# First version of a fused conv, gate, projection and full-softmax-attention block in raw Bass, with five hand-synchronised engine programs

A Trainium2 kernel in raw Bass, reviewed for correctness before it was run.

## The reference

~~~python
import numpy as np
import jax
import jax.numpy as jnp
def _softmax(x, axis=-1):
    return jax.nn.softmax(x, axis=axis)
def _gelu(x):
    return jax.nn.gelu(x, approximate=True)
def _silu(x):
    return jax.nn.silu(x)
def _sigmoid(x):
    return jax.nn.sigmoid(x)
def _layernorm(x, axis=-1, eps=1e-5):
    m = jnp.mean(x, axis=axis, keepdims=True)
    v = jnp.var(x, axis=axis, keepdims=True)
    return (x - m) / jnp.sqrt(v + eps)
def _scatter_add(tgt, idx, src, axis=0):
    return tgt.at[idx].add(src)
def _segment_sum(src, seg, n):
    return jax.ops.segment_sum(src, seg, n)
kernel_name = 'mk_conv_seq_d1_conv_nchw64_aabca4'
def setup_inputs(seed: int = 0):
    np.random.seed(seed)
    _w = jnp.asarray
    def _rec_inputs():
        import jax
        import jax.numpy as jnp
        _gk = jax.random.key(seed)
        x = -0.0009438 + 1 * jax.random.normal(jax.random.fold_in(_gk, 1), (2, 64, 96, 96), jnp.float32)
        return x
    x = _rec_inputs()
    def _L0_conv_setup():
        import jax, jax.numpy as jnp
        import numpy as np
        from jax import lax
        EPS = 1e-05
        def group_norm1(x, g, b):
            mu = jnp.mean(x, axis=(1, 2, 3), keepdims=True)
            var = jnp.var(x, axis=(1, 2, 3), keepdims=True)
            xn = (x - mu) * lax.rsqrt(var + EPS)
            return xn * g[None, :, None, None] + b[None, :, None, None]
        def dwconv(x, w, b):
            C = x.shape[1]
            k = w.shape[-1]
            p = k // 2
            out = lax.conv_general_dilated(x, w, (1, 1), [(p, p), (p, p)], dimension_numbers=('NCHW', 'OIHW', 'NCHW'), feature_group_count=C)
            return out + b[None, :, None, None]
        def conv1x1(x, w, b):
            return jnp.einsum('oc,bchw->bohw', w, x) + b[None, :, None, None]
        key = jax.random.key(seed)
        ks = jax.random.split(key, 10)
        B, C, H, W = (2, 64, 96, 96)
        s = 0.05
        return {'x': jax.random.normal(ks[0], (B, C, H, W), jnp.float32), 'n1_g': jnp.ones((C,), jnp.float32), 'n1_b': jnp.zeros((C,), jnp.float32), 'w3': jax.random.normal(ks[1], (C, 1, 3, 3), jnp.float32) * s, 'b3': jnp.zeros((C,), jnp.float32), 'w5': jax.random.normal(ks[2], (C, 1, 5, 5), jnp.float32) * s, 'b5': jnp.zeros((C,), jnp.float32), 'w7': jax.random.normal(ks[3], (C, 1, 7, 7), jnp.float32) * s, 'b7': jnp.zeros((C,), jnp.float32), 'gate_w': jax.random.normal(ks[4], (C, C), jnp.float32) * s, 'gate_b': jnp.zeros((C,), jnp.float32), 'proj_w': jax.random.normal(ks[5], (C, C), jnp.float32) * s, 'proj_b': jnp.zeros((C,), jnp.float32), 'n2_g': jnp.ones((C,), jnp.float32), 'n2_b': jnp.zeros((C,), jnp.float32), 'q_w': jax.random.normal(ks[6], (C, C), jnp.float32) * s, 'q_b': jnp.zeros((C,), jnp.float32), 'k_w': jax.random.normal(ks[7], (C, C), jnp.float32) * s, 'k_b': jnp.zeros((C,), jnp.float32), 'v_w': jax.random.normal(ks[8], (C, C), jnp.float32) * s, 'v_b': jnp.zeros((C,), jnp.float32)}
    _L0_conv_all = _L0_conv_setup()
    _L0_conv_in = {k: v for k, v in _L0_conv_all.items() if k in ('n1_g', 'n1_b', 'w3', 'b3', 'w5', 'b5', 'w7', 'b7', 'gate_w', 'gate_b', 'proj_w', 'proj_b', 'n2_g', 'n2_b', 'q_w', 'q_b', 'k_w', 'k_b', 'v_w', 'v_b', )}
    del _L0_conv_all
    return {
        "x": x,
        "L0_conv_n1_g": _L0_conv_in["n1_g"],
        "L0_conv_n1_b": _L0_conv_in["n1_b"],
        "L0_conv_w3": _L0_conv_in["w3"],
        "L0_conv_b3": _L0_conv_in["b3"],
        "L0_conv_w5": _L0_conv_in["w5"],
        "L0_conv_b5": _L0_conv_in["b5"],
        "L0_conv_w7": _L0_conv_in["w7"],
        "L0_conv_b7": _L0_conv_in["b7"],
        "L0_conv_gate_w": _L0_conv_in["gate_w"],
        "L0_conv_gate_b": _L0_conv_in["gate_b"],
        "L0_conv_proj_w": _L0_conv_in["proj_w"],
        "L0_conv_proj_b": _L0_conv_in["proj_b"],
        "L0_conv_n2_g": _L0_conv_in["n2_g"],
        "L0_conv_n2_b": _L0_conv_in["n2_b"],
        "L0_conv_q_w": _L0_conv_in["q_w"],
        "L0_conv_q_b": _L0_conv_in["q_b"],
        "L0_conv_k_w": _L0_conv_in["k_w"],
        "L0_conv_k_b": _L0_conv_in["k_b"],
        "L0_conv_v_w": _L0_conv_in["v_w"],
        "L0_conv_v_b": _L0_conv_in["v_b"],
    }
def reference(x, L0_conv_n1_g, L0_conv_n1_b, L0_conv_w3, L0_conv_b3, L0_conv_w5, L0_conv_b5, L0_conv_w7, L0_conv_b7, L0_conv_gate_w, L0_conv_gate_b, L0_conv_proj_w, L0_conv_proj_b, L0_conv_n2_g, L0_conv_n2_b, L0_conv_q_w, L0_conv_q_b, L0_conv_k_w, L0_conv_k_b, L0_conv_v_w, L0_conv_v_b):
    import jax
    import jax.numpy as jnp
    def _L0_conv_ref(x, n1_g, n1_b, w3, b3, w5, b5, w7, b7, gate_w, gate_b, proj_w, proj_b, n2_g, n2_b, q_w, q_b, k_w, k_b, v_w, v_b):
        import jax, jax.numpy as jnp
        import numpy as np
        from jax import lax
        EPS = 1e-05
        def group_norm1(x, g, b):
            mu = jnp.mean(x, axis=(1, 2, 3), keepdims=True)
            var = jnp.var(x, axis=(1, 2, 3), keepdims=True)
            xn = (x - mu) * lax.rsqrt(var + EPS)
            return xn * g[None, :, None, None] + b[None, :, None, None]
        def dwconv(x, w, b):
            C = x.shape[1]
            k = w.shape[-1]
            p = k // 2
            out = lax.conv_general_dilated(x, w, (1, 1), [(p, p), (p, p)], dimension_numbers=('NCHW', 'OIHW', 'NCHW'), feature_group_count=C)
            return out + b[None, :, None, None]
        def conv1x1(x, w, b):
            return jnp.einsum('oc,bchw->bohw', w, x) + b[None, :, None, None]
        B, C, H, W = x.shape
        h = group_norm1(x, n1_g, n1_b)
        f = dwconv(h, w3, b3) + dwconv(h, w5, b5) + dwconv(h, w7, b7)
        g = jax.nn.sigmoid(conv1x1(f, gate_w, gate_b))
        x = x + conv1x1(f * g, proj_w, proj_b)
        h = group_norm1(x, n2_g, n2_b)
        N = H * W
        q = conv1x1(h, q_w, q_b).reshape(B, C, N).transpose(0, 2, 1)
        k = conv1x1(h, k_w, k_b).reshape(B, C, N)
        v = conv1x1(h, v_w, v_b).reshape(B, C, N).transpose(0, 2, 1)
        scale = C ** (-0.5)
        attn = jax.nn.softmax(jnp.einsum('bnc,bcm->bnm', q, k) * scale, axis=-1)
        out = jnp.einsum('bnm,bmc->bnc', attn, v)
        out = out.transpose(0, 2, 1).reshape(B, C, H, W)
        return x + out
    def _gn(v, G=32, eps=1e-5):
        B_, C_, H_, W_ = v.shape
        g = v.reshape(B_, G, C_ // G, H_, W_)
        m = jnp.mean(g, axis=(2, 3, 4), keepdims=True)
        s = jnp.var(g, axis=(2, 3, 4), keepdims=True)
        return ((g - m) / jnp.sqrt(s + eps)).reshape(v.shape)
    def _ln_c(v, eps=1e-6):
        m = jnp.mean(v, axis=1, keepdims=True)
        s = jnp.var(v, axis=1, keepdims=True)
        return (v - m) / jnp.sqrt(s + eps)
    def _ln_t(v, eps=1e-5):
        m = jnp.mean(v, axis=-1, keepdims=True)
        s = jnp.var(v, axis=-1, keepdims=True)
        return (v - m) / jnp.sqrt(s + eps)
    def _to_tokens(v):
        B_, C_, H_, W_ = v.shape
        return v.reshape(B_, C_, H_ * W_).transpose(0, 2, 1)
    def _from_tokens(t, like):
        B_, C_, H_, W_ = like.shape
        return t.transpose(0, 2, 1).reshape(B_, C_, H_, W_)
    x = _L0_conv_ref(x, L0_conv_n1_g, L0_conv_n1_b, L0_conv_w3, L0_conv_b3, L0_conv_w5, L0_conv_b5, L0_conv_w7, L0_conv_b7, L0_conv_gate_w, L0_conv_gate_b, L0_conv_proj_w, L0_conv_proj_b, L0_conv_n2_g, L0_conv_n2_b, L0_conv_q_w, L0_conv_q_b, L0_conv_k_w, L0_conv_k_b, L0_conv_v_w, L0_conv_v_b)
    return x
_drawn_inputs = setup_inputs
def setup_inputs(seed=0):
    import zlib
    import numpy as np
    out = dict(_drawn_inputs(seed))
    spreads = {'L0_conv_n1_g': (1.0, 0.6),
     'L0_conv_n1_b': (0.0, 0.8),
     'L0_conv_b3': (0.0, 0.365),
     'L0_conv_b5': (0.0, 0.359),
     'L0_conv_b7': (0.0, 0.417),
     'L0_conv_gate_b': (0.0, 0.8),
     'L0_conv_proj_b': (0.0, 0.1),
     'L0_conv_n2_g': (1.0, 0.6),
     'L0_conv_n2_b': (0.0, 0.1),
     'L0_conv_q_b': (0.0, 0.8),
     'L0_conv_k_b': (0.0, 0.8),
     'L0_conv_v_b': (0.0, 0.1)}
    factors = {'L0_conv_gate_w': 6.101, 'L0_conv_q_w': 5.974, 'L0_conv_k_w': 5.855}
    for name, (base, spread) in spreads.items():
        noise = np.random.default_rng([zlib.crc32(name.encode()), seed]).standard_normal(out[name].shape)
        drawn = base * np.exp(spread * noise) if base else spread * noise
        out[name] = jnp.asarray(drawn.astype(out[name].dtype))
    for name, factor in factors.items():
        out[name] = (out[name] * factor).astype(out[name].dtype)
    return out
~~~

## The kernel

A first version; none has passed the check yet.

The kernel keeps one image on chip, its upper and lower halves stacked on partitions 0-63 and 64-127. It runs group norm, the merged 7x7 depthwise convolution (30 taps on VectorE, 19 as diagonal matmuls), the gate and the projection, then attention over 9216 tokens in 18 query blocks of 512. Scores use split fp16 operands with the negated row maximum folded into the second matmul. ScalarE takes the exponentials, TensorE weighs V, GpSimd and VectorE build the row sums, and each block's finish is delayed into the tail of the next block. All ordering is by cumulative semaphores, with one extra step after the last block.

~~~python
from contextlib import ExitStack
import numpy as np
import concourse.bass as bass
from concourse import mybir
F32 = mybir.dt.float32
F16 = mybir.dt.float16
ALU = mybir.AluOpType
ACT = mybir.ActivationFunctionType
AX = mybir.AxisListType
RMAX = bass.bass_isa.ReduceOp.max
B, C, H, W = 2, 64, 96, 96
P = 128
N = H * W
HR = H // 2
NHALF = HR * W
PAD = 3
XR = HR + 2 * PAD
HW_ = W + 2 * PAD
EPS = 1e-5
CH = 512
NCH = NHALF // CH
NBLK = N // CH
NPAIR = N // (2 * P)
NQT = CH // P
NMX = NQT * NBLK
GP = 4
NG = NPAIR // GP
NSLOT = 4
MX_OF = [2, 2, 2, 3, 2, 2, 2, 3]
TAPS = 49
DVE_TAPS = 30
PE_TAPS = TAPS - DVE_TAPS
CROWS = 4
CCH = HR // CROWS
QK_TOP = 2.0 ** 14
ONE = 2.0 ** 14
M_ROW = 1.0 / (ONE * 64)
def program(nc, x, n1_g, n1_b, w3, b3, w5, b5, w7, b7, gate_w, gate_b, proj_w, proj_b,
            n2_g, n2_b, q_w, q_b, k_w, k_b, v_w, v_b, out):
    with ExitStack() as ctx:
        def sb(name, shape, dt=F32):
            return ctx.enter_context(nc.sbuf_tensor(name, shape, dt))
        def sem(name):
            return ctx.enter_context(nc.semaphore(name))
        def flat(t):
            return t.rearrange("p a b -> p (a b)")
        x1_dram = nc.dram_tensor("x1_scratch", (B, C, N), F32, kind="Internal").ap()
        ident = sb("ident", [P, P])
        ident16 = sb("ident16", [P, P], F16)
        zero16 = sb("zero16", [P, P], F16)
        ones = sb("ones", [P, P])
        prm = sb("prm", [P, 12])
        G1, B1, G2, B2, B3, B5, B7, GB, PB, QB, KB, VB = range(12)
        w3s = sb("w3s", [P, 9])
        w5s = sb("w5s", [P, 25])
        wc = sb("wc", [P, TAPS])
        bsum = sb("bsum", [P, 1])
        wT = sb("wT", [P, 7, P])
        WG, WP, WV, WQ, WK = 0, 1, 2, 3, 5
        wstat = sb("wstat", [P, 4])
        wmax = sb("wmax", [P, 4])
        xs = sb("xs", [P, XR, W])
        hp = sb("hp", [P, XR, HW_])
        f = sb("f", [P, NHALF])
        x1 = sb("x1", [P, NHALF])
        bn = sb("bn", [P, NCH, 6])
        mv = sb("mv", [P, 2])
        tot = sb("tot", [P, 2])
        dev = sb("dev", [P, 2])
        var = sb("var", [P, 3])
        aff = sb("aff", [P, 4])
        bnd = sb("bnd", [P, 8])
        Q1 = sb("Q1", [P, N], F16)
        Q2 = sb("Q2", [P, N], F16)
        K1 = sb("K1", [P, N], F16)
        K2 = sb("K2", [P, N], F16)
        vst = sb("vst", [P, 2, 2 * GP, C])
        E = sb("E", [P, NSLOT, 2, CH])
        mxp = sb("mxp", [P, NQT, NBLK])
        m4 = sb("m4", [P, NQT])
        negm = sb("negm", [P, NQT, P], F16)
        accA = sb("accA", [P, 2, CH])
        accB = sb("accB", [P, 2, CH])
        accS = sb("accS", [P, CH])
        odd = sb("odd", [C, CH])
        rec = sb("rec", [C, CH])
        xst = sb("xst", [C, 2, CH])
        ot = sb("ot", [C, 2, CH])
        V = x1[:].rearrange("p (h t c) -> p h t c", h=2, c=C)
        T = E[:, 0:2, :, :].rearrange("p a b c -> p (a b) c")
        gs = E[:, 2, :, :]
        wnat = flat(E[:, 3, :, :])[:, 0:7 * P].rearrange("p (a b) -> p a b", a=7)
        diag = Q1[:, 0:2 * PE_TAPS * P].bitcast(F32).rearrange("p (a b) -> p a b", b=P)
        ps = ctx.enter_context(nc.psum_tensor("ps", [P, 8, CH], F32))
        S_BANK, MX_BANK, ACC_BANK = 0, 4, 6
        x_in = flat(xs[:, PAD:PAD + HR, :])
        par_in = sem("par_in")
        x_ready = sem("x_ready")
        const_ready = sem("const_ready")
        pool_step = sem("pool_step")
        dve_step = sem("dve_step")
        wc_ready = sem("wc_ready")
        diag_ready = sem("diag_ready")
        wt_ps = sem("wt_ps")
        wt_ready = sem("wt_ready")
        wmax_ready = sem("wmax_ready")
        wstat_ready = sem("wstat_ready")
        bn_done = sem("bn_done")
        m4_done = sem("m4_done")
        norm_done = sem("norm_done")
        st_in = sem("st_in")
        st_ps = sem("st_ps")
        var_ready = sem("var_ready")
        root_ready = sem("root_ready")
        aff_ready = sem("aff_ready")
        hp_act = sem("hp_act")
        hp_dve = sem("hp_dve")
        cps_ready = sem("cps_ready")
        cps_out = sem("cps_out")
        f_ready = sem("f_ready")
        gate_ready = sem("gate_ready")
        sig_ready = sem("sig_ready")
        fg_ready = sem("fg_ready")
        proj_ready = sem("proj_ready")
        x1_ready = sem("x1_ready")
        x1_stored = sem("x1_stored")
        h_ready = sem("h_ready")
        hmax_ready = sem("hmax_ready")
        hmax_all = sem("hmax_all")
        scale_ready = sem("scale_ready")
        qk_ps = sem("qk_ps")
        t_ready = sem("t_ready")
        half_ready = sem("half_ready")
        t_used = sem("t_used")
        k2_ready = sem("k2_ready")
        v_ps = sem("v_ps")
        v_out = sem("v_out")
        mx_ready = sem("mx_ready")
        mx_free = sem("mx_free")
        nm_ready = sem("nm_ready")
        mb_ready = sem("mb_ready")
        m_ready = sem("m_ready")
        s_ready = sem("s_ready")
        e_ready = sem("e_ready")
        pv_free = sem("pv_free")
        adda_free = sem("adda_free")
        addb_free = sem("addb_free")
        vst_ready = [sem("vst_ready0"), sem("vst_ready1")]
        zero_a = sem("zero_a")
        zero_b = sem("zero_b")
        sum_ready = sem("sum_ready")
        rs_ready = sem("rs_ready")
        rs_used = sem("rs_used")
        odd_ready = sem("odd_ready")
        pv_out = sem("pv_out")
        xst_ready = [sem("xst_ready0"), sem("xst_ready1")]
        o_ready = sem("o_ready")
        o_stored = [sem("o_stored0"), sem("o_stored1")]
        PER_HALF = [(n1_g, G1), (n1_b, B1), (n2_g, G2), (n2_b, B2), (b3, B3), (b5, B5), (b7, B7),
                    (gate_b, GB), (proj_b, PB), (q_b, QB), (k_b, KB), (v_b, VB)]
        TAP_LOADS = [(w3, w3s), (w5, w5s), (w7, wc)]
        MAT_LOADS = [(gate_w, WG, 0, 0), (gate_w, WG, 1, 1), (proj_w, WP, 0, 0), (proj_w, WP, 1, 1),
                     (v_w, WV, 0, 0), (v_w, WV, 1, 1)]
        MAT_LOADS += [(w, i + h, dup, h) for w, i in ((q_w, WQ), (k_w, WK)) for h in (0, 1) for dup in (0, 1)]
        N_PAR = 2 * len(PER_HALF) + 2 * len(TAP_LOADS) + len(MAT_LOADS)
        def taps(t):
            dy, dx = divmod(t, 7)
            return dy, dx
        def window(t, r0, rows):
            dy, dx = taps(t)
            return hp[:, r0 + dy:r0 + dy + rows, dx:dx + W]
        def blk(b, j):
            return NBLK * b + j
        def pair0(b, j):
            return NPAIR * blk(b, j)
        block = ctx.enter_context(nc.Block())
        @block.sync
        def _(sp):
            def load_x(b):
                for h in (0, 1):
                    r = 0 if h == 0 else HR - PAD
                    to = PAD if h == 0 else 0
                    sp.dma_start(xs[C * h:C * h + C, to:to + HR + PAD, :],
                                 x[b, :, r:r + HR + PAD, :]).then_inc(x_ready, 16)
            load_x(0)
            sp.wait_ge(const_ready, 2)
            for w, i, rh, ch in MAT_LOADS:
                sp.dma_start(wnat[C * rh:C * rh + C, i, C * ch:C * ch + C], w[:, :]).then_inc(par_in, 16)
            def load_v(b, j, par, g, gg):
                d = g if isinstance(gg, int) else g % 2
                slot = (par + d) % 2
                n = blk(b, j) * NG + (g if isinstance(gg, int) else 2 * gg + d)
                sp.wait_ge(pv_free, GP * n)
                at = (g if isinstance(gg, int) else 2 * gg + d) * (2 * GP * C)
                sp.dma_start(vst[:, slot, :, :].rearrange("p a b -> p (a b)"),
                             x1[:][:, bass.ds(at, 2 * GP * C)]
                             ).then_inc(vst_ready[slot], 16)
            def attend(b, j, par, store):
                with sp.Fori(0, NG // 2) as gg:
                    for d in (0, 1):
                        load_v(b, j, par, d, gg)
                load_v(b, j, par, NG - 1, NG // 2)
                if not (b == 0 and isinstance(j, int) and j < 2):
                    sp.wait_ge(o_ready, blk(b, j) - 1)
                sp.dma_start(xst[:, par, :], x1_dram[b, :, bass.ds(j * CH, CH)]).then_inc(xst_ready[par], 16)
                if store:
                    store_out(b, j - 2, par)
            def store_out(b, j, par):
                sp.wait_ge(o_ready, blk(b, j) + 1)
                sp.dma_start(out[b, :, bass.ds(j * CH, CH)], ot[:, par, :]).then_inc(o_stored[par], 16)
            for b in range(B):
                sp.wait_ge(x1_ready, NCH * (b + 1))
                for h in (0, 1):
                    sp.dma_start(x1_dram[b, :, h * NHALF:(h + 1) * NHALF], x1[C * h:C * h + C, :]).then_inc(x1_stored, 16)
                if b + 1 < B:
                    load_x(b + 1)
                sp.wait_ge(x1_stored, 32 * (b + 1))
                sp.wait_ge(v_out, NCH * (b + 1))
                attend(b, 0, 0, False)
                attend(b, 1, 1, False)
                with sp.Fori(1, NBLK // 2) as jj:
                    for par in (0, 1):
                        attend(b, 2 * jj + par, par, True)
                store_out(b, NBLK - 2, 0)
                store_out(b, NBLK - 1, 1)
            for par in (0, 1):
                sp.wait_ge(o_stored[par], 16 * B * NBLK // 2)
        @block.gpsimd
        def _(pool):
            nc.gpsimd.memset(ident[:], 0.0).then_inc(pool_step, 1)
            nc.gpsimd.memset(ones[:], 1.0).then_inc(const_ready, 1)
            nc.gpsimd.memset(flat(wnat), 0.0).then_inc(const_ready, 1)
            pool.wait_ge(pool_step, 1)
            nc.gpsimd.affine_select(out=ident[:], in_=ident[:], compare_op=ALU.not_equal, fill=1.0, base=0,
                                    pattern=[[-1, P]], channel_multiplier=1).then_inc(const_ready, 1)
            nc.gpsimd.memset(zero16[:], 0.0).then_inc(const_ready, 1)
            nc.gpsimd.memset(K2[C:P, :], ONE).then_inc(const_ready, 1)
            nc.gpsimd.sem_inc(adda_free, NSLOT)
            pool.wait_ge(wstat_ready, 1)
            nc.gpsimd.partition_all_reduce(wmax[:], wstat[:], P, RMAX).then_inc(wmax_ready, 1)
            def total(b, j, par):
                pool.wait_ge(addb_free, NSLOT + pair0(b, j) + NPAIR)
                pool.wait_ge(adda_free, NSLOT + pair0(b, j) + NPAIR)
                pool.wait_ge(rs_ready, blk(b, j))
                nc.gpsimd.tensor_tensor(accS[:], accA[:, par, :], accB[:, par, :], ALU.add).then_inc(sum_ready, 1)
            def attend(b, j, par, first=False):
                pool.wait_ge(sum_ready, blk(b, j) - 1 if not (b == 0 and first) else 0)
                nc.gpsimd.memset(accA[:, par, :], 0.0).then_inc(zero_a, 1)
                pool.wait_ge(zero_a, blk(b, j) + 1)
                with pool.Fori(0, NG // 2) as gg:
                    for p in range(2 * GP):
                        add_a(b, j, par, (2 * GP * gg, p))
                if not first:
                    total(b, j - 1, 1 - par)
                for p in range(GP):
                    add_a(b, j, par, (NPAIR - GP, p))
            def add_a(b, j, par, i):
                n = pair0(b, j) + i[0] + i[1]
                pool.wait_ge(e_ready, n + 1)
                pool.wait_ge(adda_free, NSLOT + n)
                nc.gpsimd.tensor_tensor(accA[:, par, :], accA[:, par, :], E[:, i[1] % NSLOT, 0, :], ALU.add
                                        ).then_inc(adda_free, 1)
            for b in range(B):
                pool.wait_ge(hmax_ready, b + 1)
                nc.gpsimd.partition_all_reduce(bnd[:, 1:2], bnd[:, 0:1], P, RMAX).then_inc(hmax_all, 1)
                attend(b, 0, 0, first=True)
                with pool.Fori(0, (NBLK - 2) // 2) as jj:
                    attend(b, 2 * jj + 1, 1)
                    attend(b, 2 * jj + 2, 0)
                attend(b, NBLK - 1, 1)
                total(b, NBLK - 1, 1)
        @block.scalar
        def _(act):
            for src, dst in TAP_LOADS:
                for h in (0, 1):
                    act.dma_start(dst[C * h:C * h + C, :], src.rearrange("c a y x -> c (a y x)")).then_inc(par_in, 16)
            for src, i in PER_HALF:
                for h in (0, 1):
                    act.dma_start(prm[C * h:C * h + C, i:i + 1], src.rearrange("(c a) -> c a", a=1)).then_inc(par_in, 16)
            def exponentials(b, j, i):
                n = pair0(b, j) + i[0] + i[1]
                slot, buf = i[1] % NSLOT, i[1] % 2
                act.wait_ge(s_ready, n + 1)
                act.wait_ge(pv_free, n + 1)
                act.wait_ge(adda_free, n + 1)
                act.wait_ge(addb_free, n + 1)
                nc.scalar.activation(flat(E[:, slot, :, :]), flat(ps[:, S_BANK + 2 * buf:S_BANK + 2 * buf + 2, :]),
                                     ACT.Exp, scale=bnd[:, 6:7]).then_inc(e_ready, 1)
            def move_odd(b, j, par):
                act.wait_ge(pv_free, NSLOT + pair0(b, j) + NPAIR)
                act.wait_ge(pv_out, blk(b, j))
                nc.scalar.activation(odd[:], ps[C:P, ACC_BANK + par, :], ACT.Copy).then_inc(odd_ready, 1)
            def attend(b, j, par, first=False):
                with act.Fori(0, NG // 2) as gg:
                    for p in range(2 * GP):
                        exponentials(b, j, (2 * GP * gg, p))
                for p in range(GP):
                    exponentials(b, j, (NPAIR - GP, p))
                    if p == 0 and not first:
                        move_odd(b, j - 1, 1 - par)
            def diagonals():
                for t in range(PE_TAPS):
                    a = nc.scalar.activation(diag[:, t, :], ident[:], ACT.Copy,
                                             scale=wc[:, DVE_TAPS + t:DVE_TAPS + t + 1])
                a.then_inc(diag_ready, 1)
            act.wait_ge(const_ready, 3)
            act.wait_ge(wc_ready, 1)
            diagonals()
            def root(n):
                act.wait_ge(var_ready, n + 1)
                nc.scalar.activation(var[:, 1:2], var[:, 0:1], ACT.Sqrt).then_inc(root_ready, 1)
            for b in range(B):
                root(2 * b)
                act.wait_ge(aff_ready, 2 * b + 1)
                if b:
                    diagonals()
                nc.scalar.activation(hp[0:C, PAD:XR, PAD:PAD + W], xs[0:C, PAD:XR, :], ACT.Identity,
                                     bias=aff[0:C, 1:2], scale=aff[0:C, 0:1]).then_inc(hp_act, 1)
                for c in range(CCH):
                    n = CCH * b + c
                    act.wait_ge(cps_ready, n + 1)
                    nc.scalar.activation(x1[:, c * CROWS * W:(c + 1) * CROWS * W],
                                         ps[:, c % 4, 0:CROWS * W], ACT.Copy).then_inc(cps_out, 1)
                for c in range(NCH):
                    n = NCH * b + c
                    act.wait_ge(gate_ready, n + 1)
                    if c >= 2:
                        act.wait_ge(fg_ready, n - 1)
                    nc.scalar.activation(gs[:, c % 2, :], ps[:, c % 2, :], ACT.Sigmoid,
                                         bias=prm[:, GB:GB + 1]).then_inc(sig_ready, 1)
                root(2 * b + 1)
                act.wait_ge(aff_ready, 2 * b + 2)
                nc.scalar.activation(f[:], x1[:], ACT.Identity, bias=aff[:, 3:4], scale=aff[:, 2:3]).then_inc(h_ready, 1)
                act.wait_ge(scale_ready, b + 1)
                for c in range(2 * NCH):
                    for k in (0, 1):
                        e = 2 * c + k
                        n = 4 * NCH * b + e
                        act.wait_ge(qk_ps, n + 1)
                        if n >= 4:
                            act.wait_ge(t_used, n - 3)
                        nc.scalar.activation(T[:, e % 4, :], ps[:, e % 4, :], ACT.Identity,
                                             bias=bnd[:, 4 + k:5 + k], scale=bnd[:, 2 + k:3 + k]).then_inc(t_ready, 1)
                    act.wait_ge(half_ready, 4 * NCH * b + 2 * c + 2)
                    nc.scalar.activation(K2[0:C, c * CH:(c + 1) * CH], K1[0:C, c * CH:(c + 1) * CH], ACT.Copy).then_inc(k2_ready, 1)
                attend(b, 0, 0, first=True)
                with act.Fori(0, (NBLK - 2) // 2) as jj:
                    attend(b, 2 * jj + 1, 1)
                    attend(b, 2 * jj + 2, 0)
                attend(b, NBLK - 1, 1)
                move_odd(b, NBLK - 1, 1)
        @block.vector
        def _(dve):
            steps = [0]
            def chain(ins):
                steps[0] += 1
                ins.then_inc(dve_step, 1)
                dve.wait_ge(dve_step, steps[0])
            nc.vector.memset(hp[:].rearrange("p a b -> p (a b)"), 0.0).then_inc(dve_step, 1)
            steps[0] += 1
            dve.sem_inc(mx_free, 2)
            dve.sem_inc(addb_free, NSLOT)
            dve.wait_ge(const_ready, 3)
            nc.vector.tensor_copy(ident16[:], ident[:]).then_inc(const_ready, 1)
            dve.wait_ge(par_in, 16 * N_PAR)
            for k, src in ((5, w5s), (3, w3s)):
                o = (7 - k) // 2
                mid = wc[:].rearrange("p (y x) -> p y x", x=7)[:, o:o + k, o:o + k]
                chain(nc.vector.tensor_tensor(mid, mid, src[:].rearrange("p (y x) -> p y x", x=k), ALU.add))
            chain(nc.vector.tensor_tensor(bsum[:], prm[:, B3:B3 + 1], prm[:, B5:B5 + 1], ALU.add))
            nc.vector.tensor_tensor(bsum[:], bsum[:], prm[:, B7:B7 + 1], ALU.add).then_inc(wc_ready, 1)
            for k, w, bias in ((0, WQ, QB), (1, WK, KB)):
                nc.vector.tensor_reduce(wstat[:, k:k + 1], wnat[:, w, :], AX.X, ALU.add, apply_absolute_value=True)
                last = nc.vector.tensor_reduce(wstat[:, 2 + k:3 + k], prm[:, bias:bias + 1], AX.X, ALU.max,
                                               apply_absolute_value=True)
            last.then_inc(wstat_ready, 1)
            dve.wait_ge(wt_ps, 1)
            nc.vector.tensor_copy(wT[:, 0:4, :].rearrange("p a b -> p (a b)"), ps[:, 0, :])
            nc.vector.tensor_copy(wT[:, 4:7, :].rearrange("p a b -> p (a b)"), ps[:, 1, 0:3 * P]).then_inc(wt_ready, 1)
            def norm(b, second, gamma, beta, col):
                dve.wait_ge(bn_done, NCH * (2 * b + second + 1))
                nc.vector.bn_aggr(mv[:], bn[:].rearrange("p a b -> p (a b)")).then_inc(st_in, 1)
                dve.wait_ge(st_ps, 4 * b + 2 * second + 1)
                chain(nc.vector.tensor_scalar(tot[:], ps[:, 7, 0:2], 1.0 / P, None, ALU.mult))
                chain(nc.vector.tensor_tensor(dev[:, 0:1], mv[:, 0:1], tot[:, 0:1], ALU.subtract))
                nc.vector.tensor_tensor(dev[:, 1:2], dev[:, 0:1], dev[:, 0:1], ALU.mult).then_inc(st_in, 1)
                dve.wait_ge(st_ps, 4 * b + 2 * second + 2)
                chain(nc.vector.scalar_tensor_tensor(out=tot[:, 1:2], in0=ps[:, 7, 2:3], scalar=1.0 / P,
                                                     in1=tot[:, 1:2], op0=ALU.mult, op1=ALU.add))
                nc.vector.tensor_scalar(var[:, 0:1], tot[:, 1:2], EPS, None, ALU.add).then_inc(var_ready, 1)
                dve.wait_ge(root_ready, 2 * b + second + 1)
                chain(nc.vector.reciprocal(tot[:, 1:2], var[:, 1:2]))
                chain(nc.vector.tensor_tensor(var[:, 2:3], tot[:, 1:2], tot[:, 1:2], ALU.mult))
                chain(nc.vector.tensor_tensor(var[:, 2:3], var[:, 2:3], var[:, 0:1], ALU.mult))
                chain(nc.vector.tensor_scalar(var[:, 2:3], var[:, 2:3], -0.5, 1.5, ALU.mult, ALU.add))
                chain(nc.vector.tensor_tensor(tot[:, 1:2], tot[:, 1:2], var[:, 2:3], ALU.mult))
                chain(nc.vector.tensor_tensor(aff[:, col:col + 1], prm[:, gamma:gamma + 1], tot[:, 1:2], ALU.mult))
                chain(nc.vector.tensor_tensor(tot[:, 0:1], tot[:, 0:1], aff[:, col:col + 1], ALU.mult))
                nc.vector.tensor_tensor(aff[:, col + 1:col + 2], prm[:, beta:beta + 1], tot[:, 0:1],
                                        ALU.subtract).then_inc(aff_ready, 1)
            def reduce_max(m, at, c):
                dve.wait_ge(mx_ready, m + 1)
                nc.vector.reduce_max(at, ps[:, MX_BANK + c % 2, :], AX.X).then_inc(mx_free, 1)
            def maxima(b, j):
                f0 = blk(b, j)
                dve.wait_ge(mx_free, 2 + NMX * (f0 + 1))
                nc.vector.reduce_max(m4[:], mxp[:], AX.X).then_inc(m4_done, 1)
                dve.wait_ge(m4_done, f0 + 1)
                dve.wait_ge(mb_ready, f0)
                nc.vector.tensor_scalar(negm[:], m4[:].unsqueeze(2).to_broadcast([P, NQT, P]), -M_ROW, None,
                                        ALU.mult).then_inc(nm_ready, 1)
                dve.wait_ge(mb_ready, f0 + 1)
                nc.vector.tensor_copy(Q2[C:P, bass.ds(j * CH, CH)], ps[C:P, MX_BANK, :]).then_inc(m_ready, 1)
            def add_b(b, j, par, i):
                n = pair0(b, j) + i[0] + i[1]
                dve.wait_ge(e_ready, n + 1)
                dve.wait_ge(addb_free, NSLOT + n)
                nc.vector.tensor_tensor(accB[:, par, :], accB[:, par, :], E[:, i[1] % NSLOT, 1, :], ALU.add
                                        ).then_inc(addb_free, 1)
            def attend(b, j, par, first=False, last=False, jhalf=None):
                n0 = pair0(b, j)
                m0 = NMX * (blk(b, j) + 1)
                if not (b == 0 and first):
                    dve.wait_ge(sum_ready, blk(b, j) - 1)
                nc.vector.memset(accB[:, par, :], 0.0).then_inc(zero_b, 1)
                dve.wait_ge(zero_b, blk(b, j) + 1)
                with dve.Fori(0, NG // 2) as gg:
                    c = 0
                    for p in range(2 * GP):
                        if not last:
                            for _ in range(MX_OF[p]):
                                reduce_max(m0 + NBLK * gg + c, mxp_at(gg, c), c)
                                c += 1
                        add_b(b, j, par, (2 * GP * gg, p))
                if not last:
                    maxima(b, j + 1)
                for p in range(GP):
                    add_b(b, j, par, (NPAIR - GP, p))
                    if p == 1 and not first:
                        finish(b, j - 1, 1 - par, jhalf)
            def mxp_at(gg, c):
                return flat(mxp[:])[:, bass.ds(NBLK * gg + c, 1)]
            def finish(b, j, par, jhalf):
                f0 = blk(b, j)
                done = (b * (NBLK // 2) + (j // 2 if jhalf is None else jhalf)) * 16
                dve.wait_ge(odd_ready, f0 + 1)
                nc.vector.tensor_tensor(odd[:], ps[0:C, ACC_BANK + par, :], odd[:], ALU.add).then_inc(pv_out, 1)
                dve.wait_ge(rs_ready, f0 + 1)
                nc.vector.reciprocal(rec[:], ps[0:C, MX_BANK + 1, :]).then_inc(rs_used, 1)
                dve.wait_ge(pv_out, f0 + 1)
                dve.wait_ge(rs_used, f0 + 1)
                nc.vector.tensor_tensor(odd[:], odd[:], rec[:], ALU.mult).then_inc(norm_done, 1)
                dve.wait_ge(norm_done, f0 + 1)
                dve.wait_ge(xst_ready[par], done + 16)
                dve.wait_ge(o_stored[par], done)
                nc.vector.scalar_tensor_tensor(out=ot[:, par, :], in0=odd[:], scalar=prm[0:C, VB:VB + 1],
                                               in1=xst[:, par, :], op0=ALU.add, op1=ALU.add).then_inc(o_ready, 1)
            for b in range(B):
                dve.wait_ge(x_ready, 32 * (b + 1))
                for c in range(NCH):
                    nc.vector.bn_stats(bn[:, c, :], x_in[:, c * CH:(c + 1) * CH]).then_inc(bn_done, 1)
                norm(b, 0, G1, B1, 0)
                dve.wait_ge(aff_ready, 2 * b + 1)
                nc.vector.tensor_scalar(hp[C:P, 0:HR + PAD, PAD:PAD + W], xs[C:P, 0:HR + PAD, :], aff[C:P, 0:1],
                                        aff[C:P, 1:2], ALU.mult, ALU.add).then_inc(hp_dve, 1)
                dve.wait_ge(hp_act, b + 1)
                dve.wait_ge(hp_dve, b + 1)
                f3 = f[:].rearrange("p (y x) -> p y x", x=W)
                chain(nc.vector.tensor_scalar(f3, window(0, 0, HR), wc[:, 0:1], bsum[:], ALU.mult, ALU.add))
                for t in range(1, DVE_TAPS):
                    chain(nc.vector.scalar_tensor_tensor(out=f3, in0=window(t, 0, HR), scalar=wc[:, t:t + 1], in1=f3,
                                                         op0=ALU.mult, op1=ALU.add))
                dve.wait_ge(cps_out, CCH * (b + 1))
                nc.vector.tensor_tensor(f[:], f[:], x1[:], ALU.add).then_inc(f_ready, 1)
                dve.wait_ge(f_ready, b + 1)
                def gated(c):
                    dve.wait_ge(sig_ready, NCH * b + c + 1)
                    at = f[:, c * CH:(c + 1) * CH]
                    nc.vector.tensor_tensor(at, at, gs[:, c % 2, :], ALU.mult).then_inc(fg_ready, 1)
                gated(0)
                for c in range(NCH):
                    n = NCH * b + c
                    if c + 1 < NCH:
                        gated(c + 1)
                    dve.wait_ge(proj_ready, n + 1)
                    at = x1[:, c * CH:(c + 1) * CH]
                    nc.vector.scalar_tensor_tensor(out=at, in0=ps[:, 2 + c % 2, :], scalar=prm[:, PB:PB + 1],
                                                   in1=x_in[:, c * CH:(c + 1) * CH], op0=ALU.add,
                                                   op1=ALU.add).then_inc(x1_ready, 1)
                    dve.wait_ge(x1_ready, n + 1)
                    nc.vector.bn_stats(bn[:, c, :], at).then_inc(bn_done, 1)
                norm(b, 1, G2, B2, 2)
                dve.wait_ge(h_ready, b + 1)
                nc.vector.tensor_reduce(bnd[:, 0:1], f[:], AX.X, ALU.max, apply_absolute_value=True).then_inc(hmax_ready, 1)
                dve.wait_ge(hmax_all, b + 1)
                dve.wait_ge(wmax_ready, 1)
                chain(nc.vector.scalar_tensor_tensor(out=bnd[:, 4:6], in0=wmax[:, 0:2], scalar=bnd[:, 1:2],
                                                     in1=wmax[:, 2:4], op0=ALU.mult, op1=ALU.add))
                chain(nc.vector.tensor_scalar(bnd[:, 4:6], bnd[:, 4:6], 1e-12, 1.0 / QK_TOP, ALU.max, ALU.mult))
                chain(nc.vector.reciprocal(bnd[:, 2:4], bnd[:, 4:6]))
                chain(nc.vector.tensor_tensor(bnd[:, 6:7], bnd[:, 4:5], bnd[:, 5:6], ALU.mult))
                chain(nc.vector.tensor_scalar(bnd[:, 6:7], bnd[:, 6:7], C ** -0.5, None, ALU.mult))
                nc.vector.tensor_tensor(bnd[:, 4:6], bnd[:, 2:4], prm[:, QB:QB + 2], ALU.mult).then_inc(scale_ready, 1)
                for c in range(2 * NCH):
                    cols = slice(c * CH, (c + 1) * CH)
                    for k, whole, low, rows in ((0, Q1, Q2, slice(0, C)), (1, K1, K1, slice(C, P))):
                        e = 2 * c + k
                        n = 4 * NCH * b + e
                        dve.wait_ge(t_ready, n + 1)
                        nc.vector.tensor_copy(whole[:, cols], T[:, e % 4, :]).then_inc(half_ready, 1)
                        dve.wait_ge(half_ready, n + 1)
                        nc.vector.tensor_tensor(low[rows, cols], T[rows, e % 4, :], whole[rows, cols],
                                                ALU.subtract).then_inc(t_used, 1)
                dve.wait_ge(x1_stored, 32 * (b + 1))
                for g in range(NCH):
                    for q in range(8):
                        c = 8 * g + q
                        reduce_max(NMX * blk(b, 0) + c, flat(mxp[:])[:, c:c + 1], c)
                    dve.wait_ge(v_ps, NCH * b + g + 1)
                    nc.vector.tensor_copy(V[:, :, NQT * g:NQT * g + NQT, :].rearrange("p h t c -> p t h c"),
                                          ps[:, ACC_BANK + g % 2, :].rearrange("p (t h c) -> p t h c", t=NQT, h=2)
                                          ).then_inc(v_out, 1)
                maxima(b, 0)
                attend(b, 0, 0, first=True)
                with dve.Fori(0, (NBLK - 2) // 2) as jj:
                    attend(b, 2 * jj + 1, 1, jhalf=jj)
                    attend(b, 2 * jj + 2, 0, jhalf=jj)
                attend(b, NBLK - 1, 1, last=True)
                finish(b, NBLK - 1, 1, None)
        @block.tensor
        def _(pe):
            pe.sem_inc(pv_free, NSLOT)
            pe.wait_ge(const_ready, 6)
            pe.wait_ge(par_in, 16 * N_PAR)
            for i in range(7):
                a = nc.tensor.transpose(ps[:, i // 4, (i % 4) * P:(i % 4 + 1) * P], wnat[:, i, :], ident[:])
            a.then_inc(wt_ps, 1)
            pe.wait_ge(wt_ready, 1)
            def stats(n):
                pe.wait_ge(st_in, n + 1)
                nc.tensor.matmul(ps[:, 7, 0:2], ones[:], mv[:], start=True, stop=True).then_inc(st_ps, 1)
                pe.wait_ge(st_in, n + 2)
                nc.tensor.matmul(ps[:, 7, 2:3], ones[:], dev[:, 1:2], start=True, stop=True).then_inc(st_ps, 1)
            def scores(b, j, i, n, peers):
                base, p = i
                buf = p % 2
                if peers is not None:
                    pe.wait_ge(e_ready, peers)
                for t in (0, 1):
                    k = bass.ds((base + p) * 2 * P + t * P, P)
                    dst = ps[:, S_BANK + 2 * buf + t, :]
                    nc.tensor.matmul(dst, K1[:, k], Q1[:, bass.ds(j * CH, CH)], start=True, stop=False)
                    a = nc.tensor.matmul(dst, K2[:, k], Q2[:, bass.ds(j * CH, CH)], start=False, stop=True)
                a.then_inc(s_ready, 1)
            def weigh(b, par, p, n, slot):
                pe.wait_ge(e_ready, n + 1)
                for t in (0, 1):
                    a = nc.tensor.matmul(ps[C * t:C * t + C, ACC_BANK + par, :], vst[:, slot, 2 * (p % GP) + t, :],
                                         E[:, p % NSLOT, t, :], start=False, stop=False, skip_group_check=True)
                a.then_inc(pv_free, 1)
            def max_scores(j, qt, m, c):
                pe.wait_ge(mx_free, m + 1)
                nc.tensor.matmul(ps[:, MX_BANK + c % 2, :], Q1[:, bass.ds(j * CH + qt * P, P)],
                                 K1[:, (c % NBLK) * CH:(c % NBLK + 1) * CH], start=True, stop=True).then_inc(mx_ready, 1)
            def spread_maxima(b, j):
                pe.wait_ge(nm_ready, blk(b, j) + 1)
                for q in range(NQT):
                    a = nc.tensor.matmul(ps[:, MX_BANK, q * P:(q + 1) * P], negm[:, q, :], ident16[:], start=True, stop=True)
                a.then_inc(mb_ready, 1)
            def row_sums(b, j):
                pe.wait_ge(sum_ready, blk(b, j) + 1)
                nc.tensor.matmul(ps[0:C, MX_BANK + 1, :], ones[:, 0:C], accS[:], start=True, stop=True).then_inc(rs_ready, 1)
            def vst_wait(b, j, par, jhalf, d, gg):
                slot = (par + d) % 2
                n = NG * (blk(b, 0) // 2) + NG * jhalf + (NG * par + d) // 2 + gg
                pe.wait_ge(vst_ready[slot], 16 * (n + 1))
                return slot
            def attend(b, j, par, jhalf, first=False, last=False):
                n0 = pair0(b, j)
                m0 = NMX * (blk(b, j) + 1)
                pe.wait_ge(pv_out, blk(b, j) - 1 if not (b == 0 and first) else 0)
                nc.tensor.matmul(ps[:, ACC_BANK + par, :], zero16[:], Q1[:, 0:CH], start=True, stop=True)
                if not first:
                    pe.wait_ge(rs_used, blk(b, j) - 1)
                with pe.Fori(0, NG // 2) as gg:
                    c = 0
                    for p in range(2 * GP):
                        n = n0 + 2 * GP * gg + p
                        scores(b, j, (2 * GP * gg, p + 1), n + 1, n)
                        if not last:
                            for _ in range(MX_OF[p]):
                                max_scores(j + 1, gg, m0 + NBLK * gg + c, c)
                                c += 1
                        if p % GP == 0:
                            slot = vst_wait(b, j, par, jhalf, p // GP, gg)
                        weigh(b, par, p, n, slot)
                slot = vst_wait(b, j, par, jhalf, NG - 1, 0)
                for p in range(GP):
                    n = n0 + NPAIR - GP + p
                    if p < GP - 1:
                        scores(b, j, (NPAIR - GP, p + 1), n + 1, n)
                    elif not last:
                        pe.wait_ge(m_ready, blk(b, j) + 2)
                        scores(b, j + 1, (0, 0), n + 1, n)
                    if p == 1 and not last:
                        spread_maxima(b, j + 1)
                    if p == 1 and not first:
                        row_sums(b, j - 1)
                    weigh(b, par, p, n, slot)
            for b in range(B):
                if b:
                    pe.wait_ge(o_ready, NBLK * b)
                stats(4 * b)
                pe.wait_ge(diag_ready, b + 1)
                pe.wait_ge(hp_act, b + 1)
                pe.wait_ge(hp_dve, b + 1)
                for c in range(CCH):
                    n = CCH * b + c
                    if c >= 4:
                        pe.wait_ge(cps_out, n - 3)
                    for t in range(PE_TAPS):
                        a = nc.tensor.matmul(ps[:, c % 4, 0:CROWS * W].rearrange("p (y x) -> p y x", x=W),
                                             diag[:, t, :], window(DVE_TAPS + t, c * CROWS, CROWS),
                                             start=(t == 0), stop=(t == PE_TAPS - 1))
                    a.then_inc(cps_ready, 1)
                def gate(c):
                    n = NCH * b + c
                    if c >= 2:
                        pe.wait_ge(sig_ready, n - 1)
                    nc.tensor.matmul(ps[:, c % 2, :], wT[:, WG, :], f[:, c * CH:(c + 1) * CH], start=True,
                                     stop=True).then_inc(gate_ready, 1)
                pe.wait_ge(f_ready, b + 1)
                gate(0)
                for c in range(NCH):
                    n = NCH * b + c
                    if c + 1 < NCH:
                        gate(c + 1)
                    pe.wait_ge(fg_ready, n + 1)
                    if c >= 2:
                        pe.wait_ge(x1_ready, n - 1)
                    nc.tensor.matmul(ps[:, 2 + c % 2, :], wT[:, WP, :], f[:, c * CH:(c + 1) * CH], start=True,
                                     stop=True).then_inc(proj_ready, 1)
                stats(4 * b + 2)
                pe.wait_ge(h_ready, b + 1)
                for c in range(2 * NCH):
                    h, cc = divmod(c, NCH)
                    for k, w in ((0, WQ + h), (1, WK + h)):
                        e = 2 * c + k
                        n = 4 * NCH * b + e
                        if e >= 4:
                            pe.wait_ge(t_ready, n - 3)
                        nc.tensor.matmul(ps[:, e % 4, :], wT[:, w, :], f[:, cc * CH:(cc + 1) * CH], start=True,
                                         stop=True).then_inc(qk_ps, 1)
                pe.wait_ge(t_used, 4 * NCH * (b + 1))
                for g in range(NCH):
                    if g >= 2:
                        pe.wait_ge(v_out, NCH * b + g - 1)
                    for q in range(8):
                        c = 8 * g + q
                        max_scores(0, c // NBLK, NMX * blk(b, 0) + c, c)
                        if q % 2:
                            t = NQT * g + q // 2
                            a = nc.tensor.matmul(ps[:, ACC_BANK + g % 2, (q // 2) * P:(q // 2 + 1) * P],
                                                 f[:, t * P:(t + 1) * P], wT[:, WV, :], start=True, stop=True)
                    a.then_inc(v_ps, 1)
                spread_maxima(b, 0)
                pe.wait_ge(k2_ready, 2 * NCH * (b + 1))
                pe.wait_ge(v_out, NCH * (b + 1))
                pe.wait_ge(m_ready, blk(b, 0) + 1)
                scores(b, 0, (0, 0), pair0(b, 0), None)
                attend(b, 0, 0, 0, first=True)
                with pe.Fori(0, (NBLK - 2) // 2) as jj:
                    attend(b, 2 * jj + 1, 1, jj)
                    attend(b, 2 * jj + 2, 0, jj + 1)
                attend(b, NBLK - 1, 1, NBLK // 2 - 1, last=True)
                row_sums(b, NBLK - 1)
_INS = ['x', 'L0_conv_n1_g', 'L0_conv_n1_b', 'L0_conv_w3', 'L0_conv_b3', 'L0_conv_w5', 'L0_conv_b5',
        'L0_conv_w7', 'L0_conv_b7', 'L0_conv_gate_w', 'L0_conv_gate_b', 'L0_conv_proj_w', 'L0_conv_proj_b',
        'L0_conv_n2_g', 'L0_conv_n2_b', 'L0_conv_q_w', 'L0_conv_q_b', 'L0_conv_k_w', 'L0_conv_k_b',
        'L0_conv_v_w', 'L0_conv_v_b']
def kernel(**inputs):
    import concourse.bacc as bacc
    from concourse.bass_utils import run_bass_kernel_spmd
    nc = bacc.Bacc("TRN2", target_bir_lowering=False, num_devices=1)
    arrays, args = {}, []
    for name in _INS:
        a = np.ascontiguousarray(inputs[name])
        arrays[f"in_{name}"] = a
        args.append(nc.dram_tensor(f"in_{name}", a.shape, mybir.dt.from_np(a.dtype), kind="ExternalInput").ap())
    out = nc.dram_tensor("out", (B, C, N), F32, kind="ExternalOutput").ap()
    program(nc, *args, out)
    r = run_bass_kernel_spmd(nc, [arrays], core_ids=[0])
    return r.results[0]["out"].reshape(B, C, H, W)
~~~

## The check

The check is the build for the chip, then a run in the instruction-level simulator with its race detector on. The run must end, and the outputs must be finite and agree with the reference within bounds. The ways it can end:

A. it passes
B. a data race: two accesses to the same memory (SBUF, PSUM or DRAM) that nothing orders, a PSUM bank conflict among them
C. a semaphore race: a wait that different increments can meet, or an increment or clear that is not ordered with a wait and can change what the wait sees
D. deadlock or hang: instructions wait on each other for ever, whether the build finds the cycle, the simulator stops, or the run times out
E. NaN or inf turns up in an output or on the way
F. wrong values: finite, but they differ from the reference by more than the check allows
G. a read of memory that was never written or still holds another tile's data, or an access out of bounds
H. the build refuses the kernel: no space, an operand or instruction that the hardware rules do not allow, or a check of the builder such as low-precision accumulation
I. the chip stops the program with an error

## The review, before the run

**Space and layout.** The SBUF tensors sum to about 203.5 KB per partition, under the roughly 208 KiB usable. PSUM is exactly eight banks, and there are 65 semaphores. `diag` needs 4864 of Q1's 9216 fp16 columns. The xs rows never loaded are never read, and hp is zeroed first. V's flat order `(h t c)` matches key tile `36h+t`, so group offset `512*g` is right.

**Setup.** `N_PAR` is 24+6+14 = 44, and waiters ask for the full total. `const_ready` reaches 3 only through GpSimd in order, and VectorE adds its one after that. PE waits for all 6.

**Front end.** Conv banks (`cps_out, n - 3`), gate (`sig_ready, n - 1`), projection (`x1_ready, n - 1`) and T slots (`t_used, n - 3`) each free the right earlier use. `load_x(1)` follows the last read of xs. V overwrites x1 only after `x1_stored`. The `bnd` chain is closed.

**Attention rings.**
- E slots: `pv_free`, `adda_free` and `addb_free` start at 4, and exp n waits for n+1, so uses up to n-4 are finished.
- Score banks: `peers = n` means exp n-1 has finished with that buffer.
- vst: `pv_free >= 4n` frees group n-2. PE's index `81b + 9*jhalf + (9*par+d)//2 + gg` equals the load number, and no slot has two loads in flight.
- Maximum banks: `MX_OF` sums to 18, and 4 trips give 72. Bank 4 is reused for the spread maxima only after `nm_ready`, and for new maxima only after `m_ready`. Bank 5 is protected by `rs_used`.
- accA, accB and accS are covered by `sum_ready` and `rs_ready`. xst and ot are covered by `o_ready` and `o_stored`.

**Deadlock.** The tightest point is the tail. VectorE sits in `maxima` until PE reaches p == 1. PE needs only exp 32 for that, which needs VectorE adds through pair 28, and 32 are done. `row_sums` needs GpSimd's `total`, which comes after pair 31. No cycle.

**Numerics.** |q'| and |k'| stay within 2^14 and the maximum row within 2^14, so fp16 holds. Rounding of the maximum cancels in the ratio. The zero matmul sets the written bits before `start=False` accumulation.

**Least trusted: `odd`.** ScalarE writes it in `move_odd`, whose guard is `act.wait_ge(pv_out, blk(b, j))`. VectorE's `finish` increments `pv_out` on its first operation, `odd = ps + odd`. It then still rewrites `odd` in `tensor_tensor(odd[:], odd[:], rec[:], ALU.mult)` and reads it in the `scalar_tensor_tensor` that raises `o_ready`. The guard therefore releases `odd` two operations early.

In the steady state something else covers this. `move_odd(j-1)` comes after exp 32 of block j. That exp waits for VectorE adds through pair 28 of block j, which follow `finish(j-2)` in program order.

After the last block the cover is gone. `move_odd(b, NBLK - 1, 1)` runs right after `attend(b, 17, 1)`, while `finish(16)` sits on VectorE after the add of pair 33 of that block. What ScalarE has observed:
- exp 35 needs `addb_free` at base+36, which is adds through pair 31 only;
- `pv_free` needs all of PE's weighings, and in that block PE waits only for `rs_used` 16 and `pv_out` 16 (b = 0), which belong to `finish(15)`;
- `row_sums(16)` needs `total(16)`, whose only wait on VectorE is for block 16's adds;
- `pv_out >= 17` is met by the first operation of `finish(16)`.

So ScalarE's write of `odd` for block 17 is unordered against the multiply and final read for block 16, in both batches. By estimated timing VectorE usually finishes first, since ScalarE waits for weighings 34 and 35. Values may therefore come out right, but no semaphore orders the accesses. Waiting on `o_ready` instead would close it.

Remaining doubt is builder acceptance: pointer scale on Copy, flat `bn_aggr` input, `partition_all_reduce`.

A 0.16, B 0.58, C 0.03, D 0.05, E 0.02, F 0.04, G 0.02, H 0.09, I 0.01

Forecast: B

## The result

The version failed with a data race.

~~~text
RaceCondition: Serialization hazard (Pool instruction with Q7 core 4 writing SBUF partitions 64-79 then Pool instruction with Q7 core 0 writing SBUF partitions 64-79): the earlier instruction is Pool instruction #10 and engine Pool is only synchronized with Pool instructions through #5 when the current instruction issues; two Q7 cores both reading, or both writing, the same 16 SBUF partitions at the same time can corrupt data and hang the Pool engine (seen on trn2 hardware). Make the Pool engine wait for the earlier instruction's completion before it issues the current one.
Earlier instruction:
I-532 :  PL Memset out=[dt.float16@zero16_set:[[128, 128], [1, 128]]] mode=Const constant=0  update:S[const_ready]++1
Current instruction:
I-533 :  PL Memset out=[dt.float16@K2_set+589824:[[9216, 64], [1, 9216]]] mode=Const constant=29696  update:S[const_ready]++1
~~~

## The repair

A later version passed the same check. Against the failing version:

~~~diff
--- before.py
+++ after.py
@@ -234,7 +234,6 @@
             nc.gpsimd.affine_select(out=ident[:], in_=ident[:], compare_op=ALU.not_equal, fill=1.0, base=0,
                                     pattern=[[-1, P]], channel_multiplier=1).then_inc(const_ready, 1)
             nc.gpsimd.memset(zero16[:], 0.0).then_inc(const_ready, 1)
-            nc.gpsimd.memset(K2[C:P, :], ONE).then_inc(const_ready, 1)
             nc.gpsimd.sem_inc(adda_free, NSLOT)
             pool.wait_ge(wstat_ready, 1)
             nc.gpsimd.partition_all_reduce(wmax[:], wstat[:], P, RMAX).then_inc(wmax_ready, 1)
@@ -243,17 +242,20 @@
                 pool.wait_ge(adda_free, NSLOT + pair0(b, j) + NPAIR)
                 pool.wait_ge(rs_ready, blk(b, j))
                 nc.gpsimd.tensor_tensor(accS[:], accA[:, par, :], accB[:, par, :], ALU.add).then_inc(sum_ready, 1)
-            def attend(b, j, par, first=False):
-                pool.wait_ge(sum_ready, blk(b, j) - 1 if not (b == 0 and first) else 0)
-                nc.gpsimd.memset(accA[:, par, :], 0.0).then_inc(zero_a, 1)
-                pool.wait_ge(zero_a, blk(b, j) + 1)
+            def attend(b, j, par, first=False, last=False):
                 with pool.Fori(0, NG // 2) as gg:
                     for p in range(2 * GP):
                         add_a(b, j, par, (2 * GP * gg, p))
-                if not first:
-                    total(b, j - 1, 1 - par)
                 for p in range(GP):
+                    if p == 0 and not first:
+                        total(b, j - 1, 1 - par)
+                    if p == 1 and not first:
+                        pool.wait_ge(sum_ready, blk(b, j))
                     add_a(b, j, par, (NPAIR - GP, p))
+                    if p == 1 and not last:
+                        nc.gpsimd.memset(accA[:, 1 - par, :], 0.0).then_inc(zero_a, 1)
+                    if p == 2 and not last:
+                        pool.wait_ge(zero_a, blk(b, j) + 2)
             def add_a(b, j, par, i):
                 n = pair0(b, j) + i[0] + i[1]
                 pool.wait_ge(e_ready, n + 1)
@@ -263,11 +265,15 @@
             for b in range(B):
                 pool.wait_ge(hmax_ready, b + 1)
                 nc.gpsimd.partition_all_reduce(bnd[:, 1:2], bnd[:, 0:1], P, RMAX).then_inc(hmax_all, 1)
+                if b:
+                    pool.wait_ge(sum_ready, blk(b, 0))
+                nc.gpsimd.memset(accA[:, 0, :], 0.0).then_inc(zero_a, 1)
+                pool.wait_ge(zero_a, blk(b, 0) + 1)
                 attend(b, 0, 0, first=True)
                 with pool.Fori(0, (NBLK - 2) // 2) as jj:
                     attend(b, 2 * jj + 1, 1)
                     attend(b, 2 * jj + 2, 0)
-                attend(b, NBLK - 1, 1)
+                attend(b, NBLK - 1, 1, last=True)
                 total(b, NBLK - 1, 1)
         @block.scalar
         def _(act):
@@ -288,7 +294,7 @@
                                      ACT.Exp, scale=bnd[:, 6:7]).then_inc(e_ready, 1)
             def move_odd(b, j, par):
                 act.wait_ge(pv_free, NSLOT + pair0(b, j) + NPAIR)
-                act.wait_ge(pv_out, blk(b, j))
+                act.wait_ge(o_ready, blk(b, j))
                 nc.scalar.activation(odd[:], ps[C:P, ACC_BANK + par, :], ACT.Copy).then_inc(odd_ready, 1)
             def attend(b, j, par, first=False):
                 with act.Fori(0, NG // 2) as gg:
@@ -362,6 +368,7 @@
             dve.sem_inc(addb_free, NSLOT)
             dve.wait_ge(const_ready, 3)
             nc.vector.tensor_copy(ident16[:], ident[:]).then_inc(const_ready, 1)
+            nc.vector.memset(K2[C:P, :], ONE).then_inc(const_ready, 1)
             dve.wait_ge(par_in, 16 * N_PAR)
             for k, src in ((5, w5s), (3, w3s)):
                 o = (7 - k) // 2
@@ -420,10 +427,6 @@
             def attend(b, j, par, first=False, last=False, jhalf=None):
                 n0 = pair0(b, j)
                 m0 = NMX * (blk(b, j) + 1)
-                if not (b == 0 and first):
-                    dve.wait_ge(sum_ready, blk(b, j) - 1)
-                nc.vector.memset(accB[:, par, :], 0.0).then_inc(zero_b, 1)
-                dve.wait_ge(zero_b, blk(b, j) + 1)
                 with dve.Fori(0, NG // 2) as gg:
                     c = 0
                     for p in range(2 * GP):
@@ -435,9 +438,14 @@
                 if not last:
                     maxima(b, j + 1)
                 for p in range(GP):
+                    if p == 2 and not last:
+                        dve.wait_ge(zero_b, blk(b, j) + 2)
                     add_b(b, j, par, (NPAIR - GP, p))
                     if p == 1 and not first:
                         finish(b, j - 1, 1 - par, jhalf)
+                    if p == 1 and not last:
+                        dve.wait_ge(sum_ready, blk(b, j))
+                        nc.vector.memset(accB[:, 1 - par, :], 0.0).then_inc(zero_b, 1)
             def mxp_at(gg, c):
                 return flat(mxp[:])[:, bass.ds(NBLK * gg + c, 1)]
             def finish(b, j, par, jhalf):
@@ -521,6 +529,10 @@
                                           ps[:, ACC_BANK + g % 2, :].rearrange("p (t h c) -> p t h c", t=NQT, h=2)
                                           ).then_inc(v_out, 1)
                 maxima(b, 0)
+                if b:
+                    dve.wait_ge(sum_ready, blk(b, 0))
+                nc.vector.memset(accB[:, 0, :], 0.0).then_inc(zero_b, 1)
+                dve.wait_ge(zero_b, blk(b, 0) + 1)
                 attend(b, 0, 0, first=True)
                 with dve.Fori(0, (NBLK - 2) // 2) as jj:
                     attend(b, 2 * jj + 1, 1, jhalf=jj)
@@ -579,9 +591,9 @@
                 n0 = pair0(b, j)
                 m0 = NMX * (blk(b, j) + 1)
                 pe.wait_ge(pv_out, blk(b, j) - 1 if not (b == 0 and first) else 0)
-                nc.tensor.matmul(ps[:, ACC_BANK + par, :], zero16[:], Q1[:, 0:CH], start=True, stop=True)
                 if not first:
                     pe.wait_ge(rs_used, blk(b, j) - 1)
+                nc.tensor.matmul(ps[:, ACC_BANK + par, :], zero16[:], Q1[:, 0:CH], start=True, stop=True)
                 with pe.Fori(0, NG // 2) as gg:
                     c = 0
                     for p in range(2 * GP):
~~~

## Which parts matter

Each of these was run through the same check:

- only the part of the repair at lines 237 to 249 (from `nc.gpsimd.memset(K2[C:P, :], ONE).then_inc(const_ready, 1)`) of the failing version: deadlocked ("DeadlockException: Deadlock detected! / simulate(): machine quiescent with 30 timeline(s) still parked — deadlock: /   core 0 I-1294: parked on SemWait { wait: SyncWait { sync_type: semaphore, id: 116, ant_name: Some("var_ready"), wait_mode: sem_ge_imm, wait_value: Some(1), wait_reg: None }, receive_overhead_ns: 8 }")
- the repair without its part at lines 253 to 266 (from `if not first:`) of the failing version: read memory that it had not written, or went out of bounds ("RuntimeError: Attempt to read data for sbuf tensor accA (id: 38) accessed memory that's uninitialized")
- the repair without its part at lines 270 to 291 (from `attend(b, NBLK - 1, 1)`) of the failing version: failed with a data race ("RaceCondition: Single-core race (core 0) / WRITE(odd) without proper synchronization with prior op READ(odd) which is DVE instruction #2279, but this WRITE is only synchronized with DVE instructions through #2276. / Prior Instruction I-4061 : DVE TensorScalarPtr wait:S[o_stored0]>=128 out=[dt.float32@ot_set:[[1024, 64], [1, 512]]] in=[dt.float32@odd_set:[[512, 64], [1, 512]], dt.float32@prm_set+11:[[12, 64], [1, 1]], dt.float32@xst_set:[[1024, 64], [1, 512]]] op0=AluOpType.add reverse0=False op1=AluOpType.add reverse1=False apply_transpose=False is_tenso")
- the repair without its part at lines 365 to 426 (from `dve.wait_ge(par_in, 16 * N_PAR)`) of the failing version: deadlocked ("DeadlockException: Deadlock detected! / simulate(): machine quiescent with 31 timeline(s) still parked — deadlock: /   core 0 I-1325: parked on SemWait { wait: SyncWait { sync_type: semaphore, id: 116, ant_name: Some("var_ready"), wait_mode: sem_ge_imm, wait_value: Some(1), wait_reg: None }, receive_overhead_ns: 8 }")
- the repair without its part at lines 438 to 441 (from `add_b(b, j, par, (NPAIR - GP, p))`) of the failing version: read memory that it had not written, or went out of bounds ("RuntimeError: Attempt to read data for sbuf tensor accB (id: 39) accessed memory that's uninitialized")
- the repair without its part at lines 524 to 585 (from `attend(b, 0, 0, first=True)`) of the failing version: read memory that it had not written, or went out of bounds ("RuntimeError: Attempt to read data for sbuf tensor accB (id: 39) accessed memory that's uninitialized")

## Why

**The fault.** These two Pool instructions run one after the other with no wait between them:

`nc.gpsimd.memset(zero16[:], 0.0).then_inc(const_ready, 1)`
`nc.gpsimd.memset(K2[C:P, :], ONE).then_inc(const_ready, 1)`

The first covers partitions 0-127. The second covers 64-127: its offset 589824 is 64 × 9216.

The message puts core 4 on partitions 64-79 for `zero16` and core 0 on the same partitions for `K2`. That fits a checker that assigns cores by counting 16-partition slices from the operand's first partition. The two memsets share no bytes; the conflict is two Q7 cores writing the same 16 partitions.

The only earlier wait in Pool's program is `pool.wait_ge(pool_step, 1)`, which covers the `ident` memset alone. So `zero16` (#10) may still be running when `K2` issues. The Trainium skill's GPSIMD Engine Reference says consecutive Pool instructions are no barrier between Q7 cores.

**The cure.** The repair deletes the Pool memset of `K2` and adds `nc.vector.memset(K2[C:P, :], ONE).then_inc(const_ready, 1)`. The second Pool writer is gone, so this cures the hazard.

Both halves are needed. `const_ready` must reach 6: four increments from Pool and two from VectorE. The run of lines 237 to 249 alone, and the run without lines 365 to 426, each lack the new VectorE memset and stop at 5. Both deadlock.

In code order, PE stops at `pe.wait_ge(const_ready, 6)`, ahead of the transposes that raise `wt_ps`. VectorE stops at `dve.wait_ge(wt_ps, 1)`, ahead of the first `norm`. ScalarE in `root(0)` is then parked on `var_ready` >= 1, as printed. The run of lines 237 to 249 alone no longer reports the Pool hazard.

**A second, separate fault.** The repair changes `act.wait_ge(pv_out, blk(b, j))` to `act.wait_ge(o_ready, blk(b, j))` in `move_odd`. Without lines 270 to 291, the check reports a write of `odd` not ordered after a read of it.

The printed reader waits for `o_stored0` >= 128. That is `done` = (0·9 + 8)·16, so it is `finish` for block 16 of batch 0. In `finish`, three compute instructions follow the one that raises `pv_out`, and the last of them reads `odd`. This fits the printed #2276 and #2279.

`o_ready` rises on that last read, so the new wait is a cure. The first failure hid this fault. That run also lacks `last=True`, but the message names only `odd`.

**The accumulator clearing.** The repair also moves the zeroing of `accA` and `accB` from the start of each block to the tail of the previous one (a batch's first block is still cleared just before it). The call of `total` is rewritten inside the tail loop but keeps its place in Pool's order. Leaving out lines 253 to 266, 438 to 441 or 524 to 585 gives an uninitialised read of `accA` or `accB`. Each of those versions drops new memsets while the old ones stay removed. These runs show the move must be made whole, not that it was needed.

**Not settled.** No run keeps the old clearing with only the `K2` and `odd` changes (not run). The zero matmul's move after `pe.wait_ge(rs_used, blk(b, j) - 1)` is not isolated either. In the old code the `pv_out` wait, with the `v_out` wait before the first blocks of a batch, already follows the last reads of that accumulator bank.

A smaller cure for the first message would be a Pool wait, on a semaphore of its own, between the two memsets (not run). The `K2` memset would then need a wait on its own completion as well, since the next Pool instruction, `partition_all_reduce(wmax[:], wstat[:], P, RMAX)`, starts at partition 0 again and `pool.wait_ge(wstat_ready, 1)` does not cover `K2`.

## On a chip

The message says the overlap of Q7 cores "can corrupt data and hang the Pool engine (seen on trn2 hardware)", so harm on a chip is claimed; the skill page supports the missing barrier between cores, but not this particular damage. The `odd` race could also give wrong values on a chip if ScalarE ran ahead of VectorE, which rests on the code alone.

## The review in hindsight

The letter was right, but the race it argued from was not the one that failed first. The `odd` argument was sound: the run without lines 270 to 291 reports that write against that read, for block 16 of batch 0. Its "in both batches" is shown for batch 0 only.

The missed fault lies in the code that the setup paragraph covers: "`const_ready` reaches 3 only through GpSimd in order". That count is not what failed, but the paragraph stopped at the increments. The partitions of the Pool instructions were not compared.

The code showed the difference. Every Pool instruction there that writes memory covers all 128 partitions except the memset of `K2[C:P, :]`, which starts at 64, and no wait stands between it and the `zero16` memset just before it. The GPSIMD page's warning that Pool instructions are no barrier between cores was the reason to stop there. That page's fixed core-to-partition mapping would not by itself predict core 0 on partitions 64-79.

## What to carry to other kernels

Where one Pool instruction follows another, compare their start partitions and look for a wait on the first one's completion; different tensors do not make the pair safe for the checker. When an initialisation moves to another engine, carry its semaphore increment along, because a missing one can become a deadlock that is reported on another engine. Guard the reuse of a scratch buffer with the increment of its last reader, not of the first operation that touches it, and check the last loop trip separately. After one race is found, expect that it may hide another.
